# A change to a kernel

A Trainium2 kernel in raw Bass. Each change is traced through the code before it is run; then its result is given, and at the end why.

## The inputs

From the reference program:

~~~python
kernel_name = 'mk_decoder_postln_d1_seqx_r2_33f22c'
~~~

The reference program's inputs, by name, type and shape:

~~~text
x: float32 [8, 100, 512]
ctx_1024: float32 [8, 722, 512]
L0_attn_key: float32 [1024, 4, 512]
L0_attn_value: float32 [1024, 4, 512]
L0_attn_u_w: float32 [1024, 512]
L0_attn_u_b: float32 [1024]
L0_attn_v_w: float32 [1024, 512]
L0_attn_v_b: float32 [1024]
L0_attn_o_w: float32 [512, 1024]
L0_attn_o_b: float32 [512]
L0_attn_pos: float32 [8, 1023]
L0_attn_zero: float32 [8, 1]
L0_attn_neg: float32 [8, 1023]
L0_xattn_Wq: float32 [512, 512]
L0_xattn_bq: float32 [512]
L0_xattn_Wk: float32 [512, 512]
L0_xattn_bk: float32 [512]
L0_xattn_Wv: float32 [512, 512]
L0_xattn_bv: float32 [512]
L0_xattn_Wo: float32 [512, 512]
L0_xattn_bo: float32 [512]
L0_ffn_W1: float32 [8, 2048, 512]
L0_ffn_W2: float32 [8, 512, 2048]
L0_ffn_Wr: float32 [8, 512]
~~~

## The kernel

This version passes the check below. Parts that the changes do not touch are left out, as marked.

~~~python
import numpy as np
import concourse.bass as bass
from concourse import mybir
F32 = mybir.dt.float32
F32R = mybir.dt.float32r
I32 = mybir.dt.int32
ALU = mybir.AluOpType
ACT = mybir.ActivationFunctionType
AX = mybir.AxisListType.X
P = 128
N, L, D = 8, 100, 512
T = N * L
HT = T // 2
KD = D // P
TILES = -(-T // P)
FULL = T // P
LAST = T - FULL * P
F1 = 2 * D
MH = F1 // P
BS = P // N
AH, AD = 16, 32
HB = AH * L // 2
G4 = AH // 4
E, DFF = 8, 2048
CAP = 256
CT = CAP // P
PASSES = -(-T // CAP)
# ... lines 28 to 34 stand in the diff
ORDER = [(1, 0), (1, 1), (2, 0), (1, 2), (2, 1), (1, 3), (2, 2), (2, 3)]
PER = len(ORDER)
W1_PIECE = [ORDER.index((1, q)) for q in range(4)]
W2_PIECE = [ORDER.index((2, q)) for q in range(4)]
EXTRA = 2
def rows(t):
    return min(P, T - t * P)
def decoder_layer(nc, x_tok, x_feat, pieces, ffn_pieces, u_b, v_b, o_b, mix_taps, bq, bk, bv_bo,
                  router_w, out):
    routed = nc.dram_tensor("routed", (BLOCKS * CAP, D), F32, kind="Internal").ap()
    expert_out = nc.dram_tensor("expert_out", (BLOCKS * CAP, D), F32, kind="Internal").ap()
    top = [-(-nc.sbuf_base // 64) * 64]
    def sb(name, shape, dt=F32, offset=None):
        if offset is None:
            offset = top[0]
            top[0] += -(-int(np.prod(shape[1:])) * 4 // 32) * 32
        return nc.alloc_sbuf_tensor_at(name, list(shape), dt, offset=offset)
    FEAT = KD * T * 4
    raw = [sb(f"raw{i}", [P, 2048]) for i in range(RING)]
    whi = [sb(f"whi{i}", [P, 2048], F32R) for i in range(RING)]
    wlo = [sb(f"wlo{i}", [P, 2048], F32R) for i in range(RING)]
# ... lines 56 to 69 left out
    x2_feat = sb("x2_feat", [P, KD, T], F32, region_a)
# ... lines 71 to 93 left out
    x2_hi = sb("x2_hi", [P, TILES, D], F32R, region_a + FEAT)
    x2_lo = sb("x2_lo", [P, TILES, D], F32R, region_a + FEAT + TILES * D * 4)
# ... lines 96 to 107 left out
    ones = sb("ones", [P, P])
    before = sb("before", [P, P])
# ... lines 110 to 119 left out
    wr = sb("wr", [P, KD, E])
    lower = sb("lower", [P, E, E])
    first_row = sb("first_row", [P, E])
    valid = sb("valid", [P, TILES, 1])
# ... lines 124 to 133 left out
    row2 = sb("row2", [P, TILES], I32)
    gate1 = sb("gate1", [P, TILES])
    gate2 = sb("gate2", [P, TILES])
    assert top[0] <= nc.sbuf_usable_end, top[0]
    router_top = [region_c]
    def sb_router(name, shape, dt=F32):
        o = router_top[0]
        router_top[0] += -(-int(np.prod(shape[1:])) * 4 // 32) * 32
        assert router_top[0] <= region_c + 2 * FEAT
        return sb(name, shape, dt, o)
    S3 = [P, TILES, E]
    logits = sb_router("logits", S3)
    lg_exp = sb_router("lg_exp", S3)
    prob = sb_router("prob", S3)
    t_a = sb_router("t_a", S3)
    rank = sb_router("rank", S3)
    pick1 = sb_router("pick1", S3)
    pick2 = sb_router("pick2", S3)
    sel = sb_router("sel", [P, TILES + 1, E], F32R)
    place = sb_router("place", S3)
# ... lines 154 to 160 stand in the diff
    place0 = sb_router("place0", [P, TILES])
    bank = nc.alloc_psum_tensor("bank", [P, 8, 512], F32)
    def sem(name):
        return nc.alloc_semaphore(name)
    x_in, small_in, o_bias_in, bias2_in = sem("x_in"), sem("small_in"), sem("o_bias_in"), sem("bias2_in")
    xt_in = [sem(f"xt_in{c}") for c in range(3)]
    v0_in, v0_hi, v0_lo = sem("v0_in"), sem("v0_hi"), sem("v0_lo")
    consts = sem("consts")
    w_in = [sem(f"w_in{i}") for i in range(RING)]
    w_hi, w_lo = sem("w_hi"), sem("w_lo")
    sq_done, rms_done, diag_done = sem("sq_done"), sem("rms_done"), sem("diag_done")
    scale_mm, scale_row_done = sem("scale_mm"), sem("scale_row_done")
    xf_hi_done, xf_lo_done, mix_done = sem("xf_hi_done"), sem("xf_lo_done"), sem("mix_done")
    u_mm, u_scaled, u_act = sem("u_mm"), sem("u_scaled"), sem("u_act")
    v_mm, v_biased, v_act = sem("v_mm"), sem("v_biased"), sem("v_act")
    y_mm, y_gated, y_hi, y_lo = sem("y_mm"), sem("y_gated"), sem("y_hi"), sem("y_lo")
    half_bias, res1 = sem("half_bias"), sem("res1")
    o_mm, r1_done, var1, std1, x1_done = sem("o_mm"), sem("r1_done"), sem("var1"), sem("std1"), sem("x1_done")
    x1t_mm, x1t_hi, x1t_lo = sem("x1t_mm"), sem("x1t_hi"), sem("x1t_lo")
    kq_mm, kq_done = sem("kq_mm"), sem("kq_done")
    res2 = sem("res2")
    va_mm, va_done = sem("va_mm"), sem("va_done")
    s_mm, s_read, s_max, s_sub, s_exp, s_total = (sem(s) for s in
                                                ("s_mm", "s_read", "s_max", "s_sub", "s_exp", "s_total"))
    s_norm = [sem(f"s_norm{r}") for r in range(2)]
    pt_mm, pt_done, pv_mm = sem("pt_mm"), sem("pt_done"), sem("pv_mm")
    at_hi, at_lo = sem("at_hi"), sem("at_lo")
    o2_mm, r2_done, var2, std2, x2_done = sem("o2_mm"), sem("r2_done"), sem("var2"), sem("std2"), sem("x2_done")
    x2t_mm, x2t_done, lg_mm = sem("x2t_mm"), sem("x2t_done"), sem("lg_mm")
    lg_shift, lg_exped, sel_done, rank_mm = sem("lg_shift"), sem("lg_exped"), sem("sel_done"), sem("rank_mm")
    slot_done, x2_hi_done, x2_lo_done = sem("slot_done"), sem("x2_hi_done"), sem("x2_lo_done")
    rows_ready, blocks_ready = sem("rows_ready"), sem("blocks_ready")
    zero_set, zeroed, scattered = sem("zero_set"), sem("zeroed"), sem("scattered")
    block_begun = sem("block_begun")
    defined, all_out = sem("defined"), sem("all_out")
    xg_in = sem("xg_in")
    xgt_mm, xgt_hi, xgt_lo = sem("xgt_mm"), sem("xgt_hi"), sem("xgt_lo")
    g1_mm, h_act, h_split_hi, h_split = sem("g1_mm"), sem("h_act"), sem("h_split_hi"), sem("h_split")
    g2_mm, y_read, y_out = sem("g2_mm"), sem("y_read"), sem("y_out")
    pick_in = [[sem(f"pick_in{t}_{c}") for c in range(2)] for t in range(TILES)]
    norm2, norm3 = sem("norm2"), sem("norm3")
    var3, std3, out_ready, out_done = sem("var3"), sem("std3"), sem("out_ready"), sem("out_done")
# ... lines 203 to 208 stand in the diff
        if i < FIRST:
            return {U0: (u_mm, 8), V0: (v_mm, TILES), U1: (u_mm, 16), V1: (v_mm, 2 * TILES),
                    O0: (o_mm, TILES), O1: (o_mm, TILES), WK: (kq_mm, 8), CTX0: (va_mm, N // 2),
                    CTX1: (va_mm, N), WQ: (kq_mm, 16), WV: (va_mm, N), WO: (o2_mm, TILES)}[i]
        return expert_piece_released(0, i - FIRST)
    def expert_piece_released(g, j):
        back = 1 if isinstance(j, int) and j < 0 else 0
        which, q = ORDER[j % PER]
        if which == 1:
            return g1_mm, (g - back) * 8 + 2 * q + 2
        return g2_mm, (g - back) * 4 + q + 1
    bc = lambda ap, shape: ap.broadcast_to(list(shape))
    def heads8(a, n, r):
        return a[:, n % 2, r * HB:(r + 1) * HB].rearrange("l (h s) -> l h s", s=L)
    with nc.Block() as block:
        @block.sync
        def _(sp):
            def load_piece(i):
                if i >= RING:
                    sp.wait_ge(w_lo, i - RING + 1)
# ... lines 229 to 238 left out
            sp.dma_start(x[:, 0:FULL, :], x_tok[0:FULL * P].rearrange("(t p) d -> p t d", p=P)).then_inc(x_in, 16)
            sp.dma_start(x[0:LAST, FULL, :], x_tok[FULL * P:T]).then_inc(x_in, 16)
# ... lines 241 to 246 left out
            sp.dma_start(wr[:], router_w).then_inc(small_in, 16)
# ... lines 248 to 252 left out
            for g in range(E):
                sp.dma_start(routed[g * CAP:(g + 1) * CAP].rearrange("(n p) d -> p n d", p=P),
                             bc(zeros[:].unsqueeze(1), [P, CT, D])).then_inc(zeroed, 16)
# ... lines 256 to 262 left out
            def load_expert_pieces(g):
                for j in range(EXTRA, PER + EXTRA):
# ... lines 265 to 268 left out
                    src = ffn_pieces[bass.ds((g & (E - 1)) * PER + j, 1)].rearrange("a p n -> (a p) n")
# ... lines 270 to 273 left out
                sp.dma_start(raw[i % RING][:], ffn_pieces[j]).then_inc(w_in[i % RING], 16)
            sp.wait_ge(blocks_ready, 1)
            blocks = sp.value_load(n_blocks[0:1, 0:1], min_val=E, max_val=BLOCKS)
            sp.wait_ge(zeroed, 16 * E)
            with sp.Fori(E - 1, blocks) as g:
                sp.dma_start(routed[bass.ds(g * CAP, CAP)].rearrange("(n p) d -> p n d", p=P),
                             bc(zeros[:].unsqueeze(1), [P, CT, D])).then_inc(zeroed, 16)
            for j in range(RING, PER + EXTRA):
                i = FIRST + j
                sp.wait_ge(w_lo, i - RING + 1)
                sp.dma_start(raw[i % RING][:], ffn_pieces[j]).then_inc(w_in[i % RING], 16)
            with sp.Fori(1, blocks) as g:
                load_expert_pieces(g)
            for t in range(TILES):
                sp.wait_ge(out_ready, t + 1)
                sp.dma_start(out[t * P:t * P + rows(t)], x[0:rows(t), t, :]).then_inc(out_done, 16)
            sp.wait_ge(out_done, 16 * TILES)
        @block.gpsimd
        def _(pool):
            pool.memset(ident[:], 0.0).then_inc(consts, 1)
# ... lines 294 to 300 stand in the diff
            pool.iota(first_row[:], [[CAP, E]], base=0, channel_multiplier=0,
                      allow_small_or_imprecise_dtypes=True).then_inc(consts, 1)
            pool.iota(slots[:], [[1, CAP]], base=1, channel_multiplier=0,
                      allow_small_or_imprecise_dtypes=True).then_inc(consts, 1)
            pool.wait_ge(consts, 10)
            pool.affine_select(out=ident[:], in_=ident[:], compare_op=ALU.not_equal, fill=1.0, base=0,
                               pattern=[[-1, P]], channel_multiplier=1).then_inc(consts, 1)
            pool.affine_select(out=before[:], in_=before[:], compare_op=ALU.is_gt, fill=0.0, base=0,
# ... lines 309 to 316 stand in the diff
            pool.wait_ge(o_bias_in, 16)
            pool.tensor_scalar(o_bias[:], o_bias[:], 0.5, None, ALU.mult).then_inc(half_bias, 1)
            pool.wait_ge(half_bias, 1)
            pool.wait_ge(sq_done, TILES)
            pool.wait_ge(mix_done, 1)
            for t in range(TILES):
                a = x[0:rows(t), t, :]
                pool.tensor_tensor(a, a, o_bias[0:rows(t)], ALU.add).then_inc(res1, 1)
            pool.wait_ge(bias2_in, 16)
            pool.wait_ge(x1t_mm, TILES)
            for r, ts in ((P, slice(0, FULL)), (LAST, slice(FULL, TILES))):
                a = x[0:r, ts, :]
                pool.tensor_tensor(a, a, bc(att_bias[0:r, 1:2, :], a.shape), ALU.add).then_inc(res2, 1)
            for n in range(N):
                for r in range(2):
                    pool.wait_ge(s_max, 2 * n + r + 1)
                    s = heads8(probs, n, r)
                    pool.tensor_tensor(s, s, bc(row_max[:, n % 2, 8 * r:8 * r + 8].unsqueeze(2), [L, 8, L]),
                                       ALU.subtract).then_inc(s_sub, 1)
                pool.wait_ge(s_total, n + 1)
                pool.tensor_tensor(s, s, bc(row_sum[:, n % 2, 8:16].unsqueeze(2), [L, 8, L]), ALU.mult)\
                    .then_inc(s_norm[1], 1)
            pool.wait_ge(w_lo, WO)
            for i in (WO, FIRST, FIRST + 1):
# ... lines 341 to 351 stand in the diff
            pool.wait_ge(zeroed, blocks * 16 + 16)
            pool.sem_inc(defined, 1)
            pool.wait_ge(defined, 1)
            for t in range(TILES):
                for to in (row1, row2):
                    pool.indirect_dma_start(
                        out=routed, out_offset=bass.IndirectOffsetOnAxis(ap=to[0:rows(t), t:t + 1], axis=0),
                        in_=x[0:rows(t), t, :], in_offset=None).then_inc(scattered, 16)
            pool.wait_ge(scattered, 32 * TILES)
            with pool.Fori(1, blocks) as g:
                pool.wait_ge(xgt_mm, g * 2)
                pool.dma_start(xg[:], routed[bass.ds(g * CAP, CAP)].rearrange("(s p) d -> p s d", p=P))\
                    .then_inc(xg_in, 16)
            pool.wait_ge(y_out, blocks * 16)
            pool.sem_inc(all_out, 1)
            pool.wait_ge(all_out, 1)
            def pick(written):
                for t in range(TILES):
                    for c, frm in enumerate((row1, row2)):
                        pool.indirect_dma_start(
                            out=picked[0:rows(t), t, c, :], out_offset=None, in_=written,
                            in_offset=bass.IndirectOffsetOnAxis(ap=frm[0:rows(t), t:t + 1], axis=0))\
                            .then_inc(pick_in[t][c], 16)
            with pool.If(blocks < E + 1):
                pick(expert_out[0:E * CAP])
# ... lines 377 to 379 left out
        def _(act):
# ... lines 381 to 389 left out
            def v_silu(g, t):
                act.wait_ge(v_biased, TILES * g + (V_ORDER.index(t) if g == 0 else t) + 1)
                act.activation(v_tok[0:rows(t), t, :], v_tok[0:rows(t), t, :], ACT.Silu).then_inc(v_act, 1)
# ... lines 393 to 408 left out
            act.wait_ge(consts, 15)
            act.wait_ge(x_in, 32)
            for t in range(TILES):
                r = rows(t)
# ... lines 413 to 445 left out
            act.wait_ge(consts, 15)
            for t in range(TILES):
                r = rows(t)
# ... lines 449 to 462 left out
            for i in range(8):
                kq(i)
                if i < TILES:
                    r = rows(i)
# ... lines 467 to 494 left out
            exp_of(1, 1)
            for n in range(N):
                turned(n, 1)
                attended_hi(n)
                if n + 1 < N:
                    turned(n + 1, 0)
                if n + 2 < N:
                    exp_of(n + 2, 0)
                    exp_of(n + 2, 1)
                if n == N // 2:
                    split_hi(WO)
            split_hi(FIRST)
            split_hi(FIRST + 1)
            def x2_out_of_psum(t):
                r = rows(t)
                act.wait_ge(x2t_mm, t + 1)
                act.activation(x2_feat[:, :, t * P:t * P + r],
                               bank[:, 4 + t % 2, :].rearrange("p (k c) -> p k c", k=KD)[:, :, 0:r],
                               ACT.Copy).then_inc(x2t_done, 1)
            def normalise(t, factors, done):
                r, b = rows(t), t % 2
# ... lines 516 to 523 stand in the diff
                act.wait_ge(var2, t + 1)
                act.activation(std[0:r, t % 2:t % 2 + 1], mv[0:r, t % 2, 1:2], ACT.Sqrt,
                               bias=eps_col[0:r, :]).then_inc(std2, 1)
# ... lines 527 to 536 stand in the diff
                i = FIRST + j
                act.wait_ge(w_in[i % RING], (g * 2 + (i // RING + 1)) * 16)
                if j >= RING or not isinstance(g, int):
                    act.wait_ge(*expert_piece_released(g, j - RING))
                else:
                    act.wait_ge(*released(i - RING))
                act.activation(whi[i % RING][:], raw[i % RING][:], ACT.Copy).then_inc(w_hi, 1)
            def expert(g):
                first = isinstance(g, int)
                for b in range(2):
                    act.wait_ge(xgt_mm, g * 2 + b + 1)
                    act.activation(xg_hi[:, 2 * b:2 * b + 2, :],
                                   bank[:, 6 + b, :].rearrange("p (k c) -> p k c", k=2), ACT.Copy)\
                       .then_inc(xgt_hi, 1)
                expert_hi(g, 2)
                if not first:
                    results(g)
                expert_hi(g, 3)
                for q, ahead in ((0, (4,)), (1, (5, 6)), (2, (7, 8)), (3, (9,))):
                    for b in range(2):
                        act.wait_ge(g1_mm, g * 8 + (2 * q + b + 1))
# ... lines 558 to 571 left out
            blocks = act.value_load(n_blocks[0:1, 0:1], min_val=E, max_val=BLOCKS)
# ... lines 573 to 576 left out
            for t in range(TILES):
                r = rows(t)
# ... lines 579 to 585 left out
        def _(dve):
            steps = [0]
            def link(ins):
                steps[0] += 1
                ins.then_inc(dve_step, 1)
                dve.wait_ge(dve_step, steps[0])
            def f(ap):
                return ap.bitcast(F32)
            def split_lo(i):
                dve.wait_ge(w_hi, i + 1)
                dve.tensor_tensor(wlo[i % RING][:], raw[i % RING][:], f(whi[i % RING][:]), ALU.subtract)\
                   .then_inc(w_lo, 1)
            def x_lo(c):
                ks, cols = X_PARTS[c]
                dve.wait_ge(xf_hi_done, c + 1)
                dve.tensor_tensor(xf_lo[:, ks, cols], x_f[:, ks, cols], f(xf_hi[:, ks, cols]), ALU.subtract)\
                   .then_inc(xf_lo_done, 1)
            def v_scale(g, t):
                r = rows(t)
# ... lines 605 to 607 left out
                dve.scalar_tensor_tensor(v_tok[0:r, t, :], bank[0:r, v_bank(g, t), :],
                                         scale_col[0:r, t:t + 1], v_bias[0:r, g * 512:(g + 1) * 512],
                                         ALU.mult, ALU.add).then_inc(v_biased, 1)
            def u_scale(g, n):
                j, hf = n // 2, n % 2
                cols = slice(hf * HT, (hf + 1) * HT)
# ... lines 614 to 616 left out
                dve.tensor_tensor(u_feat[:, j, cols], bank[:, n % 4, 0:HT], scale_row[:, cols], ALU.mult)\
                   .then_inc(u_scaled, 1)
            def gate(g, j):
# ... lines 620 to 623 left out
                for b_, c0 in ((a, 0), (a + 1, 512)):
                    u = u_feat[:, j, c0:min(c0 + 512, T)]
                    ins = dve.tensor_tensor(u, bank[:, b_, 0:u.shape[1]], u, ALU.mult)
                ins.then_inc(y_gated, 1)
                dve.wait_ge(y_hi, 4 * g + j + 1)
                dve.tensor_tensor(lo[:, j, :], u_feat[:, j, :], f(hi[:, j, :]), ALU.subtract).then_inc(y_lo, 1)
# ... lines 630 to 632 left out
            dve.tensor_tensor(wlo[0][:, 0:1024], raw[0][:, 0:1024], f(whi[0][:, 0:1024]), ALU.subtract)\
               .then_inc(v0_lo, 1)
            dve.wait_ge(w_hi, 1)
            dve.tensor_tensor(wlo[0][:, 1024:2048], raw[0][:, 1024:2048], f(whi[0][:, 1024:2048]), ALU.subtract)\
# ... lines 637 to 639 left out
            link(dve.tensor_scalar(scale_col[:], scale_col[:], 1e-8, None, ALU.add))
            link(dve.reciprocal(scale_col[:], scale_col[:]))
            dve.wait_ge(consts, 15)
            for t in range(TILES):
                r = rows(t)
                ins = dve.tensor_scalar(diag[:, t * P:t * P + r], ident[:, 0:r], scale_col[:, t:t + 1], None, ALU.mult)
# ... lines 646 to 654 left out
            dve.tensor_copy(ones_r[:], ones[:])
            dve.tensor_copy(before_r[:], before[:])
            link(dve.tensor_reduce(same_b[:], ident[:].rearrange("p (b i) -> p b i", i=N), AX, ALU.add))
            dve.tensor_tensor(mix[:].rearrange("p h (b i) -> p h b i", i=N),
                              bc(taps[:].rearrange("p (h i) -> p h i", i=N).unsqueeze(2), [P, MH, BS, N]),
                              bc(same_b[:].unsqueeze(1).unsqueeze(3), [P, MH, BS, N]), ALU.mult)\
# ... lines 661 to 678 left out
            def norm_stats(t, var):
                r, b = rows(t), t % 2
                link(dve.bn_stats(bn[0:r, b, :], x[0:r, t, :]))
                dve.bn_aggr(mv[0:r, b, :], bn[0:r, b, :]).then_inc(var, 1)
            def norm_apply(t, std_done, done):
                r, b = rows(t), t % 2
                dve.wait_ge(std_done, t + 1)
                link(dve.reciprocal(rstd[0:r, b:b + 1], std[0:r, b:b + 1]))
                dve.tensor_scalar(x[0:r, t, :], x[0:r, t, :], mv[0:r, b, 0:1], rstd[0:r, b:b + 1],
                                  ALU.subtract, ALU.mult).then_inc(done, 1)
            def norm_factors(t, std_done, applied, ready):
                r, b = rows(t), t % 2
# ... lines 691 to 693 left out
                link(dve.reciprocal(rstd[0:r, b:b + 1], std[0:r, b:b + 1]))
                dve.scalar_tensor_tensor(shift[0:r, b:b + 1], mv[0:r, b, 0:1], -1.0, rstd[0:r, b:b + 1],
                                         ALU.mult, ALU.mult).then_inc(ready, 1)
            dve.wait_ge(res1, TILES)
            for t in range(TILES):
                r = rows(t)
                dve.wait_ge(o_mm, t + 1)
                dve.scalar_tensor_tensor(x[0:r, t, :], x[0:r, t, :], 2.0, bank[0:r, t % 4, :], ALU.mult, ALU.add)\
# ... lines 702 to 708 left out
            for t in range(TILES):
                if t == 4:
                    split_lo(WQ)
                r = rows(t)
                dve.wait_ge(x1t_hi, t + 1)
                dve.tensor_tensor(x1_lo[:, :, t * P:t * P + r],
                                  bank[:, 4 + t % 2, :].rearrange("p (k c) -> p k c", k=KD)[:, :, 0:r],
                                  f(x1_hi[:, :, t * P:t * P + r]), ALU.subtract).then_inc(x1t_lo, 1)
            split_lo(WV)
            dve.wait_ge(bias2_in, 16)
            def values_biased(n):
# ... lines 720 to 722 left out
                dve.tensor_tensor(v_att[:, n % 2, :], bank[0:L, 6, :], att_bias[0:L, 0, :], ALU.add)\
                   .then_inc(va_done, 1)
            def scores_masked(n, r):
# ... lines 726 to 729 left out
                dve.tensor_tensor(s, bank[0:L, 2 * r:2 * r + 2, 0:G4 * L].rearrange("l j (g s) -> l j g s", g=G4),
                                  bc(causal[:].unsqueeze(1).unsqueeze(1), [L, 2, G4, L]), ALU.add)\
                   .then_inc(s_read, 1)
            def scores_max(n, r):
                dve.wait_ge(s_read, 2 * n + r + 1)
                dve.tensor_reduce(row_max[:, n % 2, 8 * r:8 * r + 8], heads8(probs, n, r), AX, ALU.max)\
                   .then_inc(s_max, 1)
            def normalised(n, r):
                total = row_sum[:, n % 2, 8 * r:8 * r + 8]
                dve.wait_ge(s_exp, 2 * n + r + 1)
                link(dve.tensor_reduce(total, heads8(probs, n, r), AX, ALU.add))
                if r:
                    dve.reciprocal(total, total).then_inc(s_total, 1)
                else:
                    link(dve.reciprocal(total, total))
                    dve.tensor_tensor(heads8(probs, n, r), heads8(probs, n, r), bc(total.unsqueeze(2), [L, 8, L]),
                                      ALU.mult).then_inc(s_norm[0], 1)
            def attended_lo(n):
                dve.wait_ge(at_hi, n + 1)
                mine = lambda a: a[:].rearrange("p k (l n) -> p k l n", n=N)[:, :, :, n]
                dve.tensor_tensor(mine(att_lo), bank[:, 7, 0:KD * L].rearrange("p (k c) -> p k c", k=KD),
                                  f(mine(att_hi)), ALU.subtract).then_inc(at_lo, 1)
            scores_masked(0, 0)
            scores_max(0, 0)
            scores_masked(0, 1)
            scores_max(0, 1)
            values_biased(0)
            scores_masked(1, 0)
            normalised(0, 0)
            normalised(0, 1)
            scores_masked(1, 1)
            scores_max(1, 0)
            scores_max(1, 1)
            values_biased(1)
            normalised(1, 0)
            normalised(1, 1)
            for n in range(N):
                if n + 2 < N:
                    scores_masked(n + 2, 0)
                    scores_max(n + 2, 0)
                    scores_masked(n + 2, 1)
                    scores_max(n + 2, 1)
                attended_lo(n)
                if n + 2 < N:
# ... lines 774 to 779 stand in the diff
                dve.wait_ge(o2_mm, t + 1)
                ins = dve.tensor_tensor(x[0:r, t, :], bank[0:r, t % 4, :], x[0:r, t, :], ALU.add)
                ins.then_inc(r2_done, 1)
                dve.wait_ge(r2_done, t + 1)
# ... lines 784 to 813 stand in the diff
                                          ALU.add, ALU.mult))
# ... lines 815 to 820 stand in the diff
               .then_inc(blocks_ready, 1)
            dve.tensor_scalar(over[:], places[:, 0:TILES, :], float(CAP), None, ALU.is_ge)
            link(dve.tensor_tensor(place[:], places[:, 0:TILES, :], bc(first_row[:].unsqueeze(1), S3), ALU.add))
            for c in range(2, PASSES):
                link(dve.scalar_tensor_tensor(over[:], places[:, 0:TILES, :], float(c * CAP), over[:],
                                              ALU.is_ge, ALU.add))
            link(dve.scalar_tensor_tensor(place[:], over[:], float((E - 1) * CAP), place[:], ALU.mult, ALU.add))
            dve.tensor_tensor(over[:], place[:], pick1[:], ALU.mult)
            link(dve.tensor_tensor(over2[:], place[:], pick2[:], ALU.mult))
            with nc.allow_low_precision("whole numbers"):
# ... lines 831 to 836 stand in the diff
            dve.tensor_tensor(over[:], pick1[:], prob[:], ALU.mult)
            link(dve.tensor_tensor(over2[:], pick2[:], prob[:], ALU.mult))
            dve.tensor_reduce(gate1[:], over[:], AX, ALU.add)
            link(dve.tensor_reduce(gate2[:], over2[:], AX, ALU.add))
            link(dve.tensor_tensor(r_col[:], gate1[:], gate2[:], ALU.add))
            link(dve.reciprocal(r_col2[:], r_col[:]))
            dve.tensor_tensor(gate1[:], gate1[:], r_col2[:], ALU.mult)
            link(dve.tensor_tensor(gate2[:], gate2[:], r_col2[:], ALU.mult))
            dve.wait_ge(w_lo, FIRST + 2)
            def expert_lo(g, j):
                i = FIRST + j
                dve.wait_ge(w_hi, g * PER + (i + 1))
                dve.tensor_tensor(wlo[i % RING][:], raw[i % RING][:], f(whi[i % RING][:]), ALU.subtract)\
                   .then_inc(w_lo, 1)
            def expert(g):
                first = isinstance(g, int)
                for b in range(2):
                    dve.wait_ge(xgt_hi, g * 2 + b + 1)
                    dve.tensor_tensor(xg_lo[:, 2 * b:2 * b + 2, :],
                                      bank[:, 6 + b, :].rearrange("p (k c) -> p k c", k=2),
                                      f(xg_hi[:, 2 * b:2 * b + 2, :]), ALU.subtract).then_inc(xgt_lo, 1)
                expert_lo(g, 2)
                expert_lo(g, 3)
                for q, ahead in ((0, (4,)), (1, (5, 6)), (2, (7, 8)), (3, (9,))):
# ... lines 861 to 866 left out
                    dve.tensor_tensor(h_lo[:, half, :, :], hidden[:, half, :, :], f(h_hi[:, half, :, :]),
                                      ALU.subtract).then_inc(h_split, 1)
# ... lines 869 to 871 left out
            blocks = dve.value_load(n_blocks[0:1, 0:1], min_val=E, max_val=BLOCKS)
# ... lines 873 to 878 left out
            def add_share(t, c, gate, after=None):
                r = rows(t)
# ... lines 881 to 883 left out
                return step(dve.scalar_tensor_tensor(x[0:r, t, :], picked[0:r, t, c, :], gate[0:r, t:t + 1],
                                                     x[0:r, t, :], ALU.mult, ALU.add))
            stats = None
            for t in range(TILES + 1):
                if t < TILES:
                    share = add_share(t, 0, gate1)
                if t:
                    q, rq = (t - 1) % 2, rows(t - 1)
# ... lines 892 to 900 left out
                if t < TILES:
                    dve.wait_ge(dve_step, share)
                    stats = step(dve.bn_stats(bn[0:rows(t), t % 2, :], x[0:rows(t), t, :]))
                if t:
                    dve.wait_ge(dve_step, inverse)
                    dve.scalar_tensor_tensor(shift[0:rq, q:q + 1], mv[0:rq, q, 0:1], -1.0, rstd[0:rq, q:q + 1],
                                             ALU.mult, ALU.mult).then_inc(norm3, 1)
        @block.tensor
        def _(pe):
# ... lines 910 to 917 left out
            def v_tile(g, t):
                r = rows(t)
# ... lines 920 to 936 left out
                mm.then_inc(u_mm, 1)
            def mix_head(g, j):
                idx = 4 * g + j
                if idx >= 2:
                    pe.wait_ge(y_gated, idx - 1)
                a = 6 if j % 2 == 0 else 4
                for t in range(TILES):
                    r = rows(t)
                    mm = pe.matmul(bank[:, a + t // 4, (t % 4) * P:(t % 4) * P + r],
                                   v_tok[0:r, t, j * P:(j + 1) * P], mix[0:r, 4 * g + j, 0:r],
                                   start=True, stop=True)
                mm.then_inc(y_mm, 1)
            gated = [(gated0_hi, gated0_lo), (gated1_hi, gated1_lo)]
            def project(t, half):
                r = rows(t)
                if half == 0 and t >= 4:
                    pe.wait_ge(r1_done, t - 3)
                w = wh(O1 if half else O0)
                for k in range(KD):
                    mm = mm3(bank[0:r, t % 4, :], [a[:, k, t * P:t * P + r] for a in gated[half]],
# ... lines 957 to 965 stand in the diff
                ks = range(2 * kh, 2 * kh + 2)
                pe.wait_ge(xf_hi_done, kh + 1)
                pe.wait_ge(hi_ready, 1)
                for t in range(EARLY):
                    for k in ks:
                        pe.matmul(bank[:, 4 + t, :], xf_hi[:, k, t * P:(t + 1) * P], w_hi0[:, k, :],
                                  start=(k == 0), stop=False)
                pe.wait_ge(xf_lo_done, kh + 1)
                for t in range(EARLY):
                    for k in ks:
                        pe.matmul(bank[:, 4 + t, :], xf_lo[:, k, t * P:(t + 1) * P], w_hi0[:, k, :],
                                  start=False, stop=False)
            pe.wait_ge(v0_lo, 1)
            pe.wait_ge(w_lo, V0 + 1)
            for t in range(EARLY):
                for k in range(KD):
                    mm = pe.matmul(bank[:, 4 + t, :], xf_hi[:, k, t * P:(t + 1) * P], w_lo0[:, k, :],
                                   start=False, stop=(k == KD - 1))
                mm.then_inc(v_mm, 1)
            pe.wait_ge(xf_lo_done, 3)
# ... lines 986 to 989 left out
            for hf in range(2):
                mm = pe.matmul(bank[:, 3 + hf, 0:HT], ones[:], diag[:, hf * HT:(hf + 1) * HT], start=True, stop=True)
# ... lines 992 to 1043 left out
            def x1_transpose(t):
                r = rows(t)
# ... lines 1046 to 1074 left out
            def scores(n):
                cols = slice(n * L, (n + 1) * L)
                for r in range(2):
                    if n >= 1:
                        pe.wait_ge(s_read, 2 * n + r - 1)
                    for g in range(G4):
                        for j in range(2 * r, 2 * r + 2):
                            part = slice(AD * j, AD * (j + 1))
# ... lines 1083 to 1112 left out
            scores(1)
            values(1)
            for n in range(N):
                probs_turned(n, 0)
                if 0 < n < N - 1:
                    values(n + 1)
                probs_turned(n, 1)
                if n + 2 < N:
                    scores(n + 2)
                weighted(n)
            def x2_transpose(t):
                r = rows(t)
                pe.wait_ge(x2_done, t + 1)
                if t >= 2:
                    pe.wait_ge(x2t_done, t - 1)
                for k in range(KD):
                    mm = pe.transpose(bank[:, 4 + t % 2, k * P:k * P + r], x[0:r, t, k * P:(k + 1) * P],
                                      ident[0:r, 0:r])
                mm.then_inc(x2t_mm, 1)
            def route(t):
# ... lines 1133 to 1139 stand in the diff
            pe.wait_ge(w_lo, WO + 1)
            pe.wait_ge(s_read, 2 * N)
            pe.wait_ge(pt_done, 2 * N)
            for t in range(TILES):
                r = rows(t)
                if t >= 4:
                    pe.wait_ge(r2_done, t - 3)
                for k in range(KD):
                    mm = mm3(bank[0:r, t % 4, :], [a[:, k, t * P:t * P + r] for a in (att_hi, att_lo)],
                             [a[:, k, :] for a in wh(WO)], k == 0, k == KD - 1)
                mm.then_inc(o2_mm, 1)
                if t >= 3:
                    x2_transpose(t - 3)
                if t >= 4:
                    route(t - 4)
# ... lines 1155 to 1168 stand in the diff
                w = wh(i)
                for ft in range(4):
                    b = ft // 2
                    if b * 2 == ft and (q >= 2 or not isinstance(g, int)):
                        pe.wait_ge(h_act, g * 8 + (2 * q + b - 3))
                    for k in range(KD):
                        if (q, ft, k) == (0, 0, 2):
                            pe.wait_ge(xgt_lo, g * 2 + 2)
                        mm = mm3(bank[:, 2 * (q % 2) + b, (ft % 2) * CAP:(ft % 2 + 1) * CAP],
                                 [a[:, k, ft * P:(ft + 1) * P] for a in w],
                                 [a[:, k, :] for a in (xg_hi, xg_lo)], k == 0, k == KD - 1)
                    if ft % 2:
                        mm.then_inc(g1_mm, 1)
            def through_w2(g, q, back=0):
                i = FIRST + W2_PIECE[q] - PER * back
                pe.wait_ge(w_lo, g * PER + (i + 1))
                pe.wait_ge(h_split, g * 4 + (q + 1 - 4 * back))
                if q == 0 and isinstance(g, int):
                    pe.wait_ge(rows_ready, 1)
                elif q == 0:
# ... lines 1189 to 1195 left out
            def select_block0():
                pe.wait_ge(x2_lo_done, TILES)
                for b in range(2):
                    for k in range(2 * b, 2 * b + 2):
                        for t in range(TILES):
                            if k == 0:
                                pe.wait_ge(slot_done, t + 1)
                            for i, a in enumerate((x2_hi, x2_lo)):
                                mm = pe.matmul(bank[:, 6 + b, (k % 2) * CAP:(k % 2 + 1) * CAP],
                                               a[0:rows(t), t, k * P:(k + 1) * P], slot0[0:rows(t), t, :],
# ... lines 1206 to 1229 left out
            blocks = pe.value_load(n_blocks[0:1, 0:1], min_val=E, max_val=BLOCKS)
# ... lines 1231 to 1233 left out
def kernel(x, ctx_1024, L0_attn_key, L0_attn_value, L0_attn_u_w, L0_attn_u_b, L0_attn_v_w, L0_attn_v_b,
# ... lines 1235 to 1253 left out
    w1 = np.asarray(L0_ffn_W1).reshape(E, 4, 512, KD, P).transpose(0, 1, 4, 3, 2).reshape(E, 4, P, 2048)
    w2 = np.asarray(L0_ffn_W2).reshape(E, D, 4, 4, P).transpose(0, 2, 4, 3, 1).reshape(E, 4, P, 2048)
    ffn = np.stack([(w1 if which == 1 else w2)[:, q] for which, q in ORDER], 1).reshape(E * PER, P, 2048)
# ... lines 1257 to 1260 left out
    def col(b):
        return np.asarray(b).reshape(-1, P).T
    arrays = {
        "x_tok": xt, "x_feat": by_k(xt), "pieces": pieces, "ffn_pieces": ffn,
        "u_b": col(L0_attn_u_b), "v_b": np.asarray(L0_attn_v_b), "o_b": np.asarray(L0_attn_o_b),
        "mix_taps": taps, "bq": col(L0_xattn_bq), "bk": col(L0_xattn_bk),
# ... lines 1267 to 1276 left out
~~~

## The check

Each version is built for the chip and then run in the instruction-level simulator with its race detector on. The run must end, and the outputs must be finite and agree with the reference within bounds. A version can fail by a data race, a semaphore race, a deadlock, NaN or inf, wrong values, a read of memory that it has not written, or a refusal by the build. The simulator fills memory that was never written with NaN and refuses most reads of bytes that still belong to an earlier tile. The race detector takes semaphore waits and drains, with what follows from them, as order. Queue order serves between TensorE's matmuls and transposes, except in the row-tile case below; on another engine it does not order a compute instruction's write after an earlier compute instruction's read, whatever the distance. It also counts as data races, when nothing orders them, two engines on one PSUM bank and 32-partition quadrant, reads included; two matmuls from different row tiles of one tiling mode into one bank and quadrant; and two Pool instructions in which different Q7 cores both read or both write the same 16 partitions, the cores being counted from each operand's start partition. A wait on an engine's compute instruction covers its earlier compute instructions. Most reads of SBUF or PSUM bytes last written under another tensor's name are refused, padding included.

## Change 1, to the kernel above

~~~diff
--- before.py
+++ after.py
@@ -28,7 +28,12 @@
 BLOCKS = PASSES * E
 RING = 4
 EPS = 1e-5
+TIE = 1e-37
+FIRST_RANKED = TILES - 2
 WARM = 5
+WARM_LAST = 6
+WARM_RANK = 9
+WARM_SLOT = 7
 MASKED = -1e30
 V0, U0, U1, V1, O0, O1, WK, CTX0, CTX1, WQ, WV, WO = range(12)
 FIRST = 12
@@ -154,7 +159,6 @@
     over = sb_router("over", S3)
     over2 = sb_router("over2", S3)
     gt = sb_router("gt", [P, TILES, E * E])
-    eq = sb_router("eq", [P, TILES, E * E])
     r_col = sb_router("r_col", [P, TILES])
     r_col2 = sb_router("r_col2", [P, TILES])
     m_col = sb_router("m_col", [P, 4])
@@ -203,6 +207,8 @@
     dve_step = sem("dve_step")
     V_ORDER = [0, 4, 5, 6, 1, 2, 3]
     X_PARTS = [(slice(0, 2), slice(0, HT)), (slice(2, KD), slice(0, HT)), (slice(0, KD), slice(HT, T))]
+    def logit_bank(t):
+        return 6 if t >= FIRST_RANKED else 7
     def v_bank(g, t):
         return 4 + (TILES + t) % 4 if g else (4 + t) % 8
     def released(i):
@@ -294,7 +300,7 @@
             pool.memset(ones[:], 1.0).then_inc(consts, 1)
             pool.memset(before[:], 1.0).then_inc(consts, 1)
             pool.memset(causal[:], 0.0).then_inc(consts, 1)
-            pool.memset(lower[:], 1.0).then_inc(consts, 1)
+            pool.memset(lower[:], 0.0).then_inc(consts, 1)
             pool.memset(valid[:], 1.0).then_inc(consts, 1)
             pool.memset(eps_col[:], EPS).then_inc(consts, 1)
             pool.memset(scale_col[:], 0.0).then_inc(consts, 1)
@@ -309,8 +315,8 @@
                                pattern=[[1, P]], channel_multiplier=-1).then_inc(consts, 1)
             pool.affine_select(out=causal[:], in_=causal[:], compare_op=ALU.is_ge, fill=MASKED, base=0,
                                pattern=[[-1, L]], channel_multiplier=1).then_inc(consts, 1)
-            pool.affine_select(out=lower[:], in_=lower[:], compare_op=ALU.is_gt, fill=0.0, base=0,
-                               pattern=[[1, E], [-1, E]], channel_multiplier=0).then_inc(consts, 1)
+            pool.affine_select(out=lower[:], in_=lower[:], compare_op=ALU.is_ge, fill=-TIE, base=0,
+                               pattern=[[-1, E], [1, E]], channel_multiplier=0).then_inc(consts, 1)
             pool.affine_select(out=valid[:, :, 0], in_=valid[:, :, 0], compare_op=ALU.is_ge, fill=0.0,
                                base=T - 1, pattern=[[-P, TILES]], channel_multiplier=-1).then_inc(consts, 1)
             pool.memset(zeros[:], 0.0).then_inc(zero_set, 1)
@@ -341,11 +347,6 @@
                 pool.wait_ge(w_hi, i + 1)
                 pool.tensor_tensor(wlo[i % RING][:], raw[i % RING][:], whi[i % RING][:].bitcast(F32), ALU.subtract)\
                     .then_inc(w_lo, 1)
-            for t in range(TILES):
-                r = rows(t)
-                pool.wait_ge(x2_hi_done, t + 1)
-                pool.tensor_tensor(x2_lo[0:r, t, :], x[0:r, t, :], x2_hi[0:r, t, :].bitcast(F32), ALU.subtract)\
-                    .then_inc(x2_lo_done, 1)
             pool.wait_ge(blocks_ready, 1)
             blocks = pool.value_load(n_blocks[0:1, 0:1], min_val=E, max_val=BLOCKS)
             pool.wait_ge(rows_ready, 1)
@@ -516,8 +517,7 @@
                 act.wait_ge(factors, t + 1)
                 act.activation(x[0:r, t, :], x[0:r, t, :], ACT.Identity, bias=shift[0:r, b:b + 1],
                                scale=rstd[0:r, b:b + 1]).then_inc(done, 1)
-            def x2_halves(t):
-                x2_out_of_psum(t)
+            def x2_high(t):
                 act.activation(x2_hi[0:rows(t), t, :], x[0:rows(t), t, :], ACT.Copy).then_inc(x2_hi_done, 1)
             for t in range(TILES):
                 r = rows(t)
@@ -527,10 +527,13 @@
                 if t:
                     normalise(t - 1, norm2, x2_done)
                 if t >= 2:
-                    x2_halves(t - 2)
+                    x2_out_of_psum(t - 2)
+                    x2_high(t - 2)
+            x2_out_of_psum(TILES - 2)
             normalise(TILES - 1, norm2, x2_done)
-            x2_halves(TILES - 2)
-            x2_halves(TILES - 1)
+            x2_high(TILES - 2)
+            x2_out_of_psum(TILES - 1)
+            x2_high(TILES - 1)
             act.wait_ge(lg_shift, 1)
             act.activation(lg_exp[:], t_a[:], ACT.Exp).then_inc(lg_exped, 1)
             def expert_hi(g, j):
@@ -774,6 +777,11 @@
                     normalised(n + 2, 0)
                     values_biased(n + 2)
                     normalised(n + 2, 1)
+            def x2_low(t):
+                r = rows(t)
+                dve.wait_ge(x2_hi_done, t + 1)
+                dve.tensor_tensor(x2_lo[0:r, t, :], x[0:r, t, :], f(x2_hi[0:r, t, :]), ALU.subtract)\
+                   .then_inc(x2_lo_done, 1)
             dve.wait_ge(res2, 2)
             for t in range(TILES):
                 r = rows(t)
@@ -784,30 +792,39 @@
                 norm_stats(t, var2)
                 if t:
                     norm_factors(t - 1, std2, x2_done, norm2)
+                if t >= 3:
+                    x2_low(t - 3)
             norm_factors(TILES - 1, std2, x2_done, norm2)
             link(dve.memset(logits[:], 0.0))
             dve.tensor_copy(sel[:, TILES, :], zeros[:, 0:E])
-            dve.wait_ge(lg_mm, TILES)
-            lg = bank[:, 7, 0:TILES * E].rearrange("p (t e) -> p t e", e=E)
-            dve.tensor_copy(logits[:, 0:FULL, :], lg[:, 0:FULL, :])
-            link(dve.tensor_copy(logits[0:LAST, FULL:, :], lg[0:LAST, FULL:, :]))
             col = lambda a, s=S3: bc(a[:].unsqueeze(2), s)
-            link(dve.tensor_reduce(r_col[:], logits[:], AX, ALU.max))
-            dve.tensor_tensor(t_a[:], logits[:], col(r_col), ALU.subtract).then_inc(lg_shift, 1)
-            dve.wait_ge(lg_exped, 1)
-            mine = bc(lg_exp[:].unsqueeze(3), [P, TILES, E, E])
-            other = bc(lg_exp[:].unsqueeze(2), [P, TILES, E, E])
-            gt4, eq4 = (a[:].rearrange("p t (e o) -> p t e o", e=E) for a in (gt, eq))
-            link(dve.tensor_tensor(eq4, other, mine, ALU.is_equal))
-            dve.tensor_tensor(gt4, other, mine, ALU.is_gt)
-            link(dve.tensor_tensor(eq[:], eq[:], bc(lower[:].rearrange("p e o -> p (e o)").unsqueeze(1),
-                                                    [P, TILES, E * E]), ALU.mult))
-            link(dve.tensor_tensor(gt[:], gt[:], eq[:], ALU.add))
-            link(dve.tensor_reduce(rank[:], gt4, AX, ALU.add))
-            dve.scalar_tensor_tensor(sel[:, 0:TILES, :], rank[:], 1.5, bc(valid[:], S3), ALU.is_lt, ALU.mult)\
-               .then_inc(sel_done, 1)
+            def ranked(t0, t1):
+                n = t1 - t0
+                dve.wait_ge(lg_mm, t1)
+                full = min(t1, FULL)
+                lg = bank[:, logit_bank(t0), 0:TILES * E].rearrange("p (t e) -> p t e", e=E)
+                done = dve.tensor_copy(logits[:, t0:full, :], lg[:, t0:full, :])
+                if t1 > FULL:
+                    done = dve.tensor_copy(logits[0:LAST, FULL:, :], lg[0:LAST, FULL:, :])
+                link(done)
+                ts = slice(t0, t1)
+                mine = bc(logits[:, ts, :].unsqueeze(3), [P, n, E, E])
+                other = bc(logits[:, ts, :].unsqueeze(2), [P, n, E, E])
+                g4 = gt[:, ts, :].rearrange("p t (e o) -> p t e o", e=E)
+                link(dve.tensor_tensor(g4, other, mine, ALU.subtract))
+                link(dve.tensor_tensor(gt[:, ts, :], gt[:, ts, :],
+                                       bc(lower[:].rearrange("p e o -> p (e o)").unsqueeze(1), [P, n, E * E]),
+                                       ALU.is_gt))
+                link(dve.tensor_reduce(rank[:, ts, :], g4, AX, ALU.add))
+                dve.scalar_tensor_tensor(sel[:, ts, :], rank[:, ts, :], 1.5, bc(valid[:, ts, :], [P, n, E]),
+                                         ALU.is_lt, ALU.mult).then_inc(sel_done, 1)
+            ranked(0, FIRST_RANKED)
+            x2_low(TILES - 3)
+            ranked(FIRST_RANKED, TILES)
             dve.tensor_scalar(pick1[:], rank[:], 0.0, None, ALU.is_equal)
             link(dve.tensor_scalar(pick2[:], rank[:], 1.0, None, ALU.is_equal))
+            x2_low(TILES - 2)
+            x2_low(TILES - 1)
             dve.wait_ge(rank_mm, 1)
             places = bank[:, 5, 0:(TILES + 1) * E].rearrange("p (t e) -> p t e", e=E)
             link(dve.scalar_tensor_tensor(place0[:], places[:, 0:TILES, 0], 1.0, f(sel[:, 0:TILES, 0]),
@@ -815,6 +832,8 @@
             for t in range(TILES):
                 dve.tensor_scalar(slot0[:, t, :], slots[:], place0[:, t:t + 1], None, ALU.is_equal)\
                    .then_inc(slot_done, 1)
+            link(dve.tensor_reduce(r_col[:], logits[:], AX, ALU.max))
+            dve.tensor_tensor(t_a[:], logits[:], col(r_col), ALU.subtract).then_inc(lg_shift, 1)
             link(dve.tensor_reduce(m_col[:, 0:1], places[:, TILES, :], AX, ALU.max))
             link(dve.tensor_scalar(m_col[:, 1:2], m_col[:, 0:1], float(CAP), None, ALU.is_gt))
             dve.tensor_scalar(n_blocks[:], m_col[:, 1:2], float(BLOCKS - E), float(E), ALU.mult, ALU.add)\
@@ -831,6 +850,7 @@
                 dve.tensor_reduce(row1[:], over[:], AX, ALU.add)
                 dve.tensor_reduce(row2[:], over2[:], AX, ALU.add).then_inc(rows_ready, 1)
             dve.wait_ge(rows_ready, 1)
+            dve.wait_ge(lg_exped, 1)
             link(dve.tensor_reduce(r_col[:], lg_exp[:], AX, ALU.add))
             link(dve.reciprocal(r_col2[:], r_col[:]))
             link(dve.tensor_tensor(prob[:], lg_exp[:], col(r_col2), ALU.mult))
@@ -957,9 +977,11 @@
                              [a[:, k, :] for a in w], half == 0 and k == 0, half == 1 and k == KD - 1)
                 if half:
                     mm.then_inc(o_mm, 1)
+            def keep_warm(n):
+                for _ in range(n):
+                    pe.matmul(bank[:, 3, 0:P], ones[:], ones[:], start=True, stop=True)
             pe.wait_ge(consts, 10)
-            for _ in range(WARM):
-                pe.matmul(bank[:, 3, 0:P], ones[:], ones[:], start=True, stop=True)
+            keep_warm(WARM)
             w_hi0, w_lo0 = wh(V0)
             EARLY = HT // P
             for kh, hi_ready in ((0, v0_hi), (1, w_hi)):
@@ -1133,7 +1155,7 @@
                 r = rows(t)
                 pe.wait_ge(x2t_done, t + 1)
                 for k in range(KD):
-                    mm = pe.matmul(bank[0:r, 7, t * E:(t + 1) * E], x2_feat[:, k, t * P:t * P + r], wr[:, k, :],
+                    mm = pe.matmul(bank[0:r, logit_bank(t), t * E:(t + 1) * E], x2_feat[:, k, t * P:t * P + r], wr[:, k, :],
                                    start=(k == 0), stop=(k == KD - 1))
                 mm.then_inc(lg_mm, 1)
             pe.wait_ge(at_lo, N)
@@ -1155,14 +1177,20 @@
             for t in range(TILES - 3, TILES):
                 x2_transpose(t)
                 route(t - 1)
+                if t == TILES - 2:
+                    pe.wait_ge(r2_done, 4)
+                    keep_warm(WARM_LAST)
             route(TILES - 1)
-            pe.wait_ge(sel_done, 1)
+            pe.wait_ge(r2_done, TILES)
+            keep_warm(WARM_RANK)
+            pe.wait_ge(sel_done, 2)
             mm = pe.matmul(bank[:, 5, 0:(TILES + 1) * E], before_r[:], sel[:].rearrange("p t e -> p (t e)"),
                            start=True, stop=False)
             for t in range(TILES):
                 mm = pe.matmul(bank[:, 5, (t + 1) * E:(TILES + 1) * E], ones_r[:],
                                bc(sel[:, t:t + 1, :], [P, TILES - t, E]), start=False, stop=(t == TILES - 1))
             mm.then_inc(rank_mm, 1)
+            keep_warm(WARM_SLOT)
             def through_w1(g, q):
                 i = FIRST + W1_PIECE[q]
                 pe.wait_ge(w_lo, g * PER + (i + 1))
~~~

### Trace

1. Hunks in order.
 - Constants: TIE, FIRST_RANKED = 7-2 = 5, three warm counts.
 - `eq` removed; `r_col`, `r_col2`, `m_col`, `place0` move down 7*64*4 = 1792 bytes.
 - `logit_bank`: bank 7 for t = 0..4, bank 6 for t = 5, 6.
 - `lower` is now 0 or -1e-37.
 - Pool's `x2_lo` loop is removed.
 - ACT splits `x2_halves` and reorders its tail.
 - DVE gains `x2_low`, calls it from t = 3, and ranks in two parts on logits. `lg_shift` moves behind `slot0`, and the `lg_exped` wait moves later.
 - PE: `keep_warm` on bank 3, route bank choice, `sel_done` 2.

2. Values of `lower`. The select tests `-e + o >= 0`; true keeps 0, false (o < e) gives -1e-37. The new test is `other - mine > lower[e,o]`. A tie with o < e gives 0 > -1e-37, which counts 1. A tie with o > e gives 0 > 0, which counts 0. For o = e the count is 0. Could a truly smaller `other` pass? Its difference would have to be below 1e-37 in size, and fp32 logits of ordinary size do not differ by that little. 1e-37 exceeds the smallest normal 1.18e-38, so flushing does not remove it. The same lowest-index tie rule results. Comparing logits instead of exponentials keeps the order, exp being monotone, apart from values that rounding made equal.

3. Shapes. `ranked(0,5)`: full = 5, and the copy takes `lg[:, 0:5, :]` from bank 7, all written by 128-row routes. `ranked(5,7)`: full = 6, and the copy takes column group 5 from bank 6, then `[0:32, 6:]`. Rows 32..127 of tile 6 in `logits` hold the linked memset's 0, so no unwritten PSUM is read. `g4` is [P,n,8,8], three free dims. `rank` slices 0:5 and 5:7 cover all seven tiles before `pick1` reads them.

4. DVE self-ordering in `ranked`: copies, subtraction, in-place compare and reduce are each behind a `link`. A link on the last copy covers the first. The `sel` write is unlinked. Who reads it on DVE? `place0`, after `rank_mm`, which PE raises after `wait_ge(sel_done, 2)`. That closes it. `sel[:, TILES, :]` is an earlier DVE copy, also covered by `sel_done`.

5. Bank 6 before `route(5)`. Its earlier reader is `values_biased(7)` at n = 5, ahead of `attended_lo(7)`. PE waited `at_lo >= 8`, `s_read >= 16` and `pt_done >= 16` before the o2 products, so this read is finished. Tile 5 uses columns 40:48 and tile 6 columns 48:56. Start flags clear bits of finished groups only, and data survive.

6. Banks during ranking. DVE reads bank 7 after `lg_mm >= 5`; PE then writes bank 6 (route 5, 6), bank 4 (transpose 6) and bank 3. No write reaches bank 7 until `select_block0`, which waits `x2_lo_done >= 7`. `x2_low(6)` follows both calls of `ranked` on DVE, so that wait covers the reads of banks 6 and 7. The rank product writes bank 5; its last reader is ACT's output of transpose 5, covered by `x2t_done >= 6` in `route(5)`.

7. `keep_warm` on bank 3. Tiles 0..6 of o2 use banks 0,1,2,3,0,1,2, so only tile 3 uses bank 3. `wait_ge(r2_done, 4)` covers DVE's read of it. The later calls follow `r2_done >= 7`; the last follows with no reader of bank 3 until ACT waits `g1_mm`. The next PE writes are on the same queue with full row tiles. The Trainium skill's PSUM page requires two engines to be kept apart by bank and quadrant, and these waits do so. `ones` is allocated with no offset, hence in its own bytes on the printed lines.

8. Pool's removed waits. It had waited `x2_hi_done` up to 7, which covered ACT's writes of `x` before the scatter of `x[0:rows(t), t, :]`. Is that now open? Pool waits `blocks_ready`; DVE raises it after `x2_low(6)`, which waited `x2_hi_done >= 7`. ACT's x2_high(6) comes after all the `norm2` normalise calls. The scatter is therefore ordered. PE's read of `x2_hi` is covered likewise through `x2_lo_done`.

9. `x2_low` on DVE: both inputs start at partition 0, and the F32R output matches the other low halves. `x2_lo` sits at region_a+27136; the owners of the same bytes are left out. The old Pool write for tile 0 needed `x2_hi_done >= 1`, and the new one needs the same. Pool's older accesses of `probs` precede `s_norm`, then PE, then `at_hi`, on which DVE waited; DVE's own earlier reads reach it through `at_lo`, PE and ACT. No order is lost. `x2_lo_done` has one incrementing engine, DVE.

10. Read-after-write on ACT for x2_high(5): `x2_out_of_psum(5)` precedes it and waits `x2t_mm >= 6`, which PE raises after `x2_done >= 6`. For tile 6 the corresponding count is 7. Both hold.

11. Deadlock walk. DVE trip t = 3 waits `x2_hi_done >= 1`: ACT trip 2 needs var2 3, norm2 2, `x2t_mm` 1. PE gives the last in its trip 3, after o2(3), with `x2_done` 1. Trip t = 6 waits count 4: ACT trip 5 needs transpose 3, done in PE trip 6, whose o2 waits `r2_done >= 3`. All are supplied.
 - Tail: ACT `x2_out_of_psum(5)` needs transpose 5, which needs `x2_done` 6 (ACT trip 6) and `x2t_done` 4. Ahead of it PE passes route 3 (`x2t_done` 4) and route 4 comes after. Then `normalise(6)` needs norm2 7, raised before DVE starts ranking. Transpose 6, routes 5 and 6, `lg_mm` 7, then `sel_done` 2 follow.
 - DVE raises `lg_shift` before it waits `lg_exped`; ACT waits nothing from DVE after that in between.

12. `r_col` reuse: the second reduce overwrites it after `lg_exped`, and ACT waited `lg_shift`, raised by the reader of `r_col`. `t_a` has `logits` and `r_col` behind links.

13. The moved `r_col` to `place0` lie in bytes `eq` (and their own tail) held, inside the router area; `prob`, `over` and `over2` in that area are used equally late. The owners of region_c's earlier bytes are not shown, yet `eq` was written there at a like time.

14. Weighing: no fault found. The riskiest new access is DVE's bank 6 and 7 read against PE's later selection writes, closed by `pe.wait_ge(x2_lo_done, TILES)` after both rankings. Next is the scatter of `x`, closed through `blocks_ready`. Residual doubt sits in left-out allocations. The version is expected to pass.

Verdict before the run: it passes the check (chance of passing: 90 in 100).

### Result

The version passed the check.

## Why change 1 passed

A near version failed with a data race:

~~~text
PsumBankConflict: PSUM bank conflict (core 0): PE WRITE(bank) and the earlier DVE READ(bank) both use PSUM bank 7, partitions 0-31, and nothing orders them: the earlier instruction is DVE instruction #254 and engine PE is only synchronized with DVE instructions through #251.
Prior Instruction I-1716 : DVE TensorCopy wait:S[lg_mm]>=5 out=[dt.float32@logits_130_set:[[56, 128], [1, 40]]] in=[dt.float32@bank_set+3584:[[4096, 128], [1, 40]]]  update:S[dve_step]++1
[cut]
~~~

From that version to this one:

~~~diff
--- before.py
+++ after.py
@@ -208,4 +208,6 @@
     V_ORDER = [0, 4, 5, 6, 1, 2, 3]
     X_PARTS = [(slice(0, 2), slice(0, HT)), (slice(2, KD), slice(0, HT)), (slice(0, KD), slice(HT, T))]
+    def logit_bank(t):
+        return 6 if t >= FIRST_RANKED else 7
     def v_bank(g, t):
         return 4 + (TILES + t) % 4 if g else (4 + t) % 8
@@ -796,5 +798,4 @@
             link(dve.memset(logits[:], 0.0))
             dve.tensor_copy(sel[:, TILES, :], zeros[:, 0:E])
-            lg = bank[:, 7, 0:TILES * E].rearrange("p (t e) -> p t e", e=E)
             col = lambda a, s=S3: bc(a[:].unsqueeze(2), s)
             def ranked(t0, t1):
@@ -802,4 +803,5 @@
                 dve.wait_ge(lg_mm, t1)
                 full = min(t1, FULL)
+                lg = bank[:, logit_bank(t0), 0:TILES * E].rearrange("p (t e) -> p t e", e=E)
                 done = dve.tensor_copy(logits[:, t0:full, :], lg[:, t0:full, :])
                 if t1 > FULL:
@@ -1154,5 +1156,5 @@
                 pe.wait_ge(x2t_done, t + 1)
                 for k in range(KD):
-                    mm = pe.matmul(bank[0:r, 7, t * E:(t + 1) * E], x2_feat[:, k, t * P:t * P + r], wr[:, k, :],
+                    mm = pe.matmul(bank[0:r, logit_bank(t), t * E:(t + 1) * E], x2_feat[:, k, t * P:t * P + r], wr[:, k, :],
                                    start=(k == 0), stop=(k == KD - 1))
                 mm.then_inc(lg_mm, 1)
~~~

The riskiest overlap is DVE's first ranking against PE's last routes. `ranked(0, FIRST_RANKED)` copies PSUM after `lg_mm` reaches 5, while `route(5)` and `route(6)` are still to come on PE, and neither waits for that copy. `return 6 if t >= FIRST_RANKED else 7` makes this safe: tiles 0 to 4 use bank 7, tiles 5 and 6 use bank 6.

The near version fixed both routing and `lg` to bank 7. Its message names a DVE TensorCopy with `wait:S[lg_mm]>=5` and 40 elements per partition (5 tiles × 8 experts), and a PE write ordered only through DVE #251, against reader #254. The writer is cut; it is likely `route(5)`. Disjoint columns do not help. The check's rule and the skill's PSUM page both count bank and quadrant.

The kernel before the change also used only bank 7, but its `dve.wait_ge(lg_mm, TILES)` put every route before the read. In this version the bank 6 copy waits for `lg_mm` 7, and PE's later selection writes to banks 6 and 7 wait for `x2_lo_done` 7, raised after both rankings.

The trace in hindsight. The forecast was right. Step 6 decided it: during the bank 7 read PE writes banks 6, 4 and 3. Recounted, routes 5 and 6 use bank 6, transpose 6 uses bank 4, and the warm products use bank 3. One aside is false: step 13's "(and their own tail)". The four tensors take 4 × 32 = 128 bytes, so after moving down they lie wholly in the first bytes of the 1792 that `eq` held; nothing rests on it. 

Step 14 ranked the selection writes as riskiest. They are closed as stated, but the near run shows that the tighter pair was routes 5 and 6 against the first copy, which only the bank split closes.

The passing result settles, for the checker, the doubts of steps 9, 13 and 14 about left-out allocations. Those steps rested partly on lines not printed. A chip run: not run.

To carry over. When a consumer of one PSUM bank is split so that it reads after part of the producer's matmuls, check that the remaining matmuls write another bank or wait for the read; disjoint columns in the same bank and quadrant still conflict.
